# A change to a kernel

A Trainium2 kernel in raw Bass. Each change is traced through the code before it is run; then its result is given, and at the end why.

## The inputs

The reference program's inputs, by name, type and shape:

~~~text
x: float32 [32, 128, 128]
cond_1024: float32 [32, 128]
L0_cond_W: float32 [128, 256]
L0_cond_b: float32 [128]
L0_cond_alpha: float32 [128]
L0_attn_Wq: float32 [128, 128]
L0_attn_bq: float32 [128]
L0_attn_Wk: float32 [128, 128]
L0_attn_bk: float32 [128]
L0_attn_Wv: float32 [128, 128]
L0_attn_bv: float32 [128]
L0_attn_Wo: float32 [128, 128]
L0_attn_bo: float32 [128]
L0_attn_rel_k_emb: float32 [257, 8]
L0_attn_rel_v_emb: float32 [257, 8]
L0_cond2_Wx: float32 [128, 128]
L0_cond2_Wh: float32 [128, 128]
L0_cond2_b: float32 [128]
L0_ffn_router_w: float32 [8, 128]
L0_ffn_expert_w1: float32 [8, 512, 128]
L0_ffn_expert_b1: float32 [8, 512]
L0_ffn_expert_w2: float32 [8, 128, 512]
L0_ffn_expert_b2: float32 [8, 128]
~~~

## The kernel

This version passes the check below. Parts that the changes do not touch are left out, as marked.

~~~python
from contextlib import ExitStack
import concourse.bass as bass
from concourse import mybir
F32 = mybir.dt.float32
U32 = mybir.dt.uint32
I32 = mybir.dt.int32
ALU = mybir.AluOpType
ACT = mybir.ActivationFunctionType
AX = mybir.AxisListType
P = 128
B = 32
T = 128
D = 128
H = 16
DH = D // H
QUAD = 4
NHG = H // QUAD
BANK = 512
E = 8
FF = 512
FC = FF // P
TC = BANK // B
NCH = T // TC
JT = BANK // P
GB = 4
NG = B // GB
N = B * T
NT = N // P
CAP = N + P
NS = 71
NULL = NS - 2 * N // P
MT = NT + 1
REL = 2 * T - 1
LOWEST = -3.0e38
def build(nc, a):
    with ExitStack() as ctx:
        def sb(name, shape, dt=F32):
            return ctx.enter_context(nc.sbuf_tensor(name, shape, dt))
        def sem(name):
            return ctx.enter_context(nc.semaphore(name))
        s2_dram = nc.dram_tensor("s2_scratch", (H * B, T, T), F32).ap()
        ident = sb("ident", [P, P])
        q_all = sb("q_all", [P, B, T])
        wz, wh = sb("wz", [P, D]), sb("wh", [P, D])
        wq, wk, wv, wo = (sb(n, [P, D]) for n in ("wq", "wk", "wv", "wo"))
        wx2, wh2 = sb("wx2", [P, D]), sb("wh2", [P, D])
        cols = sb("cols", [P, 6])
        bv_bc = sb("bv_bc", [P, D])
        leak = sb("leak", [P, 1])
        hs = sb("hs", [P, T, B])
        k_all = sb("k_all", [P, B, T])
        wod, wf = sb("wod", [P, D]), sb("wf", [P, D])
        bias2 = sb("bias2", [P, 1])
        hc = sb("hc", [P, B])
        OT = q_all[:].rearrange("p b t -> p (b t)").rearrange("p (t b) -> p t b", b=B)
        xT = k_all[:].rearrange("p b t -> p (b t)").rearrange("p (t b) -> p t b", b=B)
        TOT = hs[:].rearrange("p t b -> p (t b)").rearrange("p (b h d) -> p b h d", h=H, d=DH)
# ... lines 58 to 64 stand in the diff
        V9 = sba("V9", [P, B, H, DH + 1])
        relv = sba("relv", [P, T, DH])
        scan = ctx.enter_context(ExitStack())
        def sbs(name, shape, dt=F32):
            return scan.enter_context(nc.sbuf_tensor(name, shape, dt))
        xT1 = sbs("xT1", [P, T, B])
        h0 = sbs("h0", [P, B])
        xz = [sbs(f"xz{i}", [P, TC, B, 2]) for i in range(2)]
        gl = sbs("gl", [P, B, 2])
        pre = sbs("pre", [P, B, 2])
        mask = sbs("mask", [P, QUAD])
        RK = sbs("RK", [P, REL])
        QD = [sbs(f"QD{i}", [P, QUAD, QUAD, B]) for i in range(3)]
        SETS = 4
        stage = [sbs(f"s2stage{i}", [P, NHG, QUAD, T]) for i in range(SETS)]
        banks = ctx.enter_context(nc.psum_tensor("banks", [P, 8 * BANK], F32))
        ps = [banks[:, i * BANK:(i + 1) * BANK] for i in range(8)]
# ... lines 82 to 99 left out
        s_kz = sem("key_blocks_cleared")
        s_kb = [sem(f"key_blocks_loaded{i}") for i in range(2)]
# ... lines 102 to 118 left out
        def load_keys(sp, g):
            for h in range(QUAD):
                sp.dma_start(KB[g % 2][h::QUAD, h], k_all[h::QUAD, 4 * g:4 * g + 4, :]).then_inc(s_kb[g % 2], 16)
        s2_in = s2_dram.rearrange("(h p r) q k -> q h p r k", h=H, r=2)
        def load_relative(sp, U):
            b, half = U // 2, U % 2
            src = s2_in[:, b % H:b % H + 1, half * HH:(half + 1) * HH, b // H:b // H + 1, :]
            sp.dma_start(s2t[U % RING][:], src.rearrange("q a p r k -> q (a p r) k")).then_inc(s_s2l[U % RING], 16)
        def values(pe, g, bank):
            for j in range(4):
                mm = pe.matmul(ps[bank][:, j * D:(j + 1) * D], hs[:, :, 4 * g + j], wv[:], start=True, stop=True)
            mm.then_inc(s_vps, 1)
        def copy_values(dve, g, bank):
            dve.wait_ge(s_vps, g + 1)
            dve.tensor_tensor(V9[:, 4 * g:4 * g + 4, :, 0:DH], ps[bank][:].rearrange("p (b h d) -> p b h d", b=4, d=DH),
                              bv_bc[:].rearrange("p (h d) -> p h d", d=DH).unsqueeze(1).broadcast_to([P, 4, H, DH]),
                              ALU.add).then_inc(s_vf, 1)
        def quad(G):
            return slice(QUAD * G, QUAD * G + QUAD)
        with nc.Block() as block:
            @block.sync
            def _(sp):
                for dst, src in ((wz[:], a["wz"]), (wh[:], a["wh"]), (h0[:], a["condT"]), (cols[:], a["cols"])):
                    sp.dma_start(dst, src).then_inc(s_scan_in, 16)
                sp.dma_start(xT1[:, 0:TC, :], a["xT"][:, 0:TC, :]).then_inc(s_x[0], 16)
                sp.dma_start(xz[0][:], a["xz"][:, 0:TC]).then_inc(s_xz[0], 16)
# ... lines 145 to 147 left out
                sp.dma_start(xT1[:, TC:, :], a["xT"][:, TC:, :]).then_inc(s_x[1], 16)
                sp.dma_start(xz[1][:], a["xz"][:, TC:2 * TC]).then_inc(s_xz[1], 16)
# ... lines 150 to 154 left out
                for G in range(NQ):
                    m = (G + 1) // QUAD
                    if (G + 1) % QUAD == 0 and 1 <= m < NCH - 1:
                        sp.wait_ge(s_pre, m * TC)
# ... lines 159 to 171 left out
            def _(pe):
                pe.wait_ge(s_scan_in, 16 * 4)
                def column_products(bank, lo, hi, w, moving, first, last):
                    for c in range(QUAD):
                        at = slice(32 * c, 32 * c + 32)
                        mm = pe.matmul(ps[bank][at, lo:hi], w[:, at], moving, start=first, stop=last,
                                       tile_position=(0, 32 * c), skip_group_check=True)
                    return mm
                def project(w, bank, G):
                    return column_products(bank, 0, QUAD * B, w, hs[:, quad(G), :], True, True)
                def input_sums(G):
                    if G == 0 or G == QUAD:
                        pe.wait_ge(s_x[G // QUAD], 16)
# ... lines 185 to 211 left out
                for t in range(T):
# ... lines 213 to 216 left out
                    column_products(SG % 2, k * B, (k + 1) * B, wh, state(t - 1), False, True).then_inc(s_gpre, 1)
# ... lines 218 to 234 left out
                for g in range(VG // 2):
# ... lines 236 to 240 left out
                    if g == 0:
                        pe.wait_ge(s_qf, NQ)
                        pe.matmul(ps[2][:, 0:D], wod[:], wx2[:], start=True, stop=True)
                        pe.matmul(ps[2][:, D:D + 1], wx2[:], cols[:, 4:5], start=True, stop=True).then_inc(s_wf, 1)
            @block.scalar
            def _(act):
# ... lines 247 to 255 left out
                for t in range(T):
# ... lines 257 to 261 left out
                    act.activation(hs[:, t, :], pre[:, :, 1], ACT.Tanh).then_inc(s_h, 1)
# ... lines 263 to 278 left out
                act.wait_ge(s_kz, 2)
# ... lines 280 to 283 left out
            def _(dve):
                dve.wait_ge(s_scan_in, 16 * 4)
                dve.tensor_scalar(leak[:], cols[:, 1:2], -1.0, 1.0, ALU.mult, ALU.add).then_inc(s_leak, 1)
                def copy_queries(G):
                    sums = ps[2][:, 0:QUAD * B].rearrange("p (t b) -> p t b", b=B)
                    dve.wait_ge(s_qps, G + 1)
                    dve.tensor_scalar(q_all[:, :, quad(G)].rearrange("p b t -> p t b"), sums, cols[:, 2:3], None,
                                      ALU.add).then_inc(s_qf, 1)
                def copy_scores(G, x):
# ... lines 293 to 296 left out
                    lo, hi = parts[x]
                    dve.tensor_copy(stage[G % SETS][:, lo:hi].rearrange("p g q k -> p (g q k)"),
                                    banks[:, (4 + lo) * BANK:(4 + hi) * BANK]).then_inc(s_s2c, 1)
                for t in range(T):
                    SG, k = t // QUAD, t % QUAD
                    G = SG - 2
                    if t % TC == 0:
                        dve.wait_ge(s_xz[t // TC % 2], 16 * (t // TC // 2 + 1))
                    dve.wait_ge(s_gate, t + 1)
                    dve.tensor_tensor_scan(pre[:].rearrange("p b x -> p (b x)"),
                                           xz[t // TC % 2][:, t % TC].rearrange("p b x -> p (b x)"),
                                           gl[:].rearrange("p b x -> p (b x)"), 0.0, ALU.mult, ALU.add)\
# ... lines 309 to 319 left out
                for h in (2, 3):
                    op = dve.tensor_scalar(QD[(NQ - 1) % 3][:, :, h, :],
                                           q_all[:, :, quad(NQ - 1)].rearrange("p b t -> p t b"),
                                           mask[:, h:h + 1], None, ALU.mult)
                op.then_inc(s_qe, 1)
                for G in (NQ - 2, NQ - 1):
                    dve.wait_ge(s_s2, G + 1)
                    dve.wait_ge(s_s2w[G % SETS], 16 * (G // SETS))
                    dve.tensor_copy(stage[G % SETS][:, 0:2].rearrange("p g q k -> p (g q k)"),
                                    banks[:, 4 * BANK:6 * BANK]).then_inc(s_s2e, 1)
# ... lines 330 to 332 left out
                dve.wait_ge(s_wf, 1)
                dve.tensor_copy(wf[:], ps[2][:, 0:D])
                dve.tensor_tensor(bias2[:], ps[2][:, D:D + 1], cols[:, 5:6], ALU.add).then_inc(s_wfc, 1)
            @block.gpsimd
# ... lines 337 to 343 stand in the diff
                    if G >= 3:
                        pool.wait_ge(s_s2, G - 2)
                    for h in range(QUAD if G < NQ - 1 else 2):
                        t = QUAD * (G + 1) + 1 + h // 2
                        if h % 2 == 0 and t < T:
                            pool.wait_ge(s_pre, t + 1)
                        op = pool.tensor_scalar(QD[G % 3][:, :, h, :], q_all[:, :, quad(G)].rearrange("p b t -> p t b"),
                                                mask[:, h:h + 1], None, ALU.mult)
# ... lines 352 to 355 left out
        def column_products(pe, bank, lo, hi, w, moving, first=True, last=True):
            for c in range(QUAD):
                at = slice(32 * c, 32 * c + 32)
                mm = pe.matmul(ps[bank][at, lo:hi], w[:, at], moving, start=first, stop=last,
# ... lines 360 to 367 stand in the diff
            UG = 2 * GB
            NU = NG * UG
            LEAD = 3
            PAIRS = B // 2
            QL = 32
            QJ = T // QL
            JOBS = 4
            JOB_AT = (1, 2, 3, 4)
            PIECE_AT = (5, 6, 8, 9)
# ... lines 377 to 382 stand in the diff
            w1e = sb4("w1e", [P, BANK])
            w2e = sb4("w2e", [P, GBH, QL])
# ... lines 385 to 390 stand in the diff
            s_sub = sem("maxima_subtracted")
            s_tr = sem("scores_transposed")
            s_exp = sem("numerators_ready")
            s_zero = sem("product_bank_cleared")
            s_w1 = sem("value_products_ready")
# ... lines 396 to 402 stand in the diff
            s_w2t = sem("relative_value_products_turned")
            s_w2n = sem("relative_value_products_normalised")
            s_tot = sem("totals_cleared")
            s_acc1 = sem("value_products_added")
            s_acc2 = sem("relative_value_products_added")
# ... lines 408 to 413 stand in the diff
                return 0 if g < 1 else 2 * (min(g, NG) - 1) + (sum(x % 2 == odd and x < s for x in JOB_AT) if g < NG else 0)
            def bank6_jobs(S):
                return max(0, (S - 1) // 2) + relative_jobs(S, 1)
            def w1_copied(b):
                return bank6_jobs(2 * b + 2) + 1
            def pieces_before(S):
                return sum(UG * (g + 1) + x < S for g in range(NG - 1)
                           for x in (PIECE_AT if g < NG - 2 else LAST_PIECE_AT))
            with nc.Block() as block:
                @block.sync
                def _(sp):
                    for U in range(RING // 2, NU):
                        if U >= RING:
                            sp.wait_ge(s_add, U - RING + 1)
                        load_relative(sp, U)
# ... lines 429 to 438 stand in the diff
                        pool.wait_ge(s_add, U + 1)
                        pool.tensor_tensor(sc[U % RING][:], sc[U % RING][:],
                                           mx[U % RING][:].unsqueeze(2).broadcast_to([P, HH, T]), ALU.subtract)\
                            .then_inc(s_sub, 1)
                    def add_value(b):
                        if b == 0:
                            pool.wait_ge(s_tot, 2)
# ... lines 446 to 461 stand in the diff
                    for U in range(LEAD):
                        shift(U)
                    for S in range(NU + 3):
                        if S + LEAD < NU:
# ... lines 466 to 468 left out
                        if S in (2, 3):
                            clear(S - 2)
                        if S >= 4 and S % 2 == 0:
# ... lines 472 to 479 stand in the diff
                        g = b // GB
                        if b % GB == 0:
                            pe.wait_ge(s_kb[g % 2], (g // 2 + 1) * (16 * QUAD))
                        if b:
                            pe.wait_ge(s_add, 2 * b)
                        for j in range(QUAD):
                            mm = pe.matmul(ps[j][:], q_all[32 * j:32 * j + 32, b, :],
                                           KB[g % 2][32 * j:32 * j + 32, :, b % GB, :], start=True, stop=True,
                                           tile_position=(32 * j, 0))
                            if j % 2:
                                mm.then_inc(s_s1, 1)
                    def turn_scores(U):
                        pe.wait_ge(s_sub, U + 1)
                        for x in range(2):
                            if U:
                                pe.wait_ge(s_exp, 2 * U - 1 + x)
                            blocked = ps[4 + x][:].rearrange("p (a q h x) -> p a h q x", a=2, h=2, x=2)
                            for j in range(4):
                                mm = pe.transpose(blocked[:, j // 2, j % 2], sc[U % RING][:, 4 * x + j, :], ident[:])
                            mm.then_inc(s_tr, 1)
                    def value_product(b):
                        S = 2 * b + 2
                        if b % GB == 0:
                            pe.wait_ge(s_vf, b // GB + 1)
                        if b == 0:
                            pe.wait_ge(s_zero, 1)
                        else:
                            pe.wait_ge(s_e6, bank6_jobs(S))
                        pe.wait_ge(s_exp, 2 * S)
                        for h in range(H):
                            i, j = h // QJ, h % QJ
                            bh = b % GB * H + h
                            mm = pe.matmul(ps[6][32 * j:32 * j + DH + 1, i * T:(i + 1) * T], V9[:, b, h, :],
                                           PT[b // GB % 2][:, bh // 2, 0:T // 2, bh % 2, :], start=True, stop=True,
                                           tile_position=(0, 32 * j))
                        mm.then_inc(s_w1, 1)
                    def relative_product(g, k, bank):
                        for ql in range(k * QPJ, (k + 1) * QPJ):
                            for j in range(QJ):
                                q = QL * j + ql
                                mm = pe.matmul(ps[bank][32 * j:32 * j + DH, ql % QPJ * GBH:(ql % QPJ + 1) * GBH],
                                               relv[:, T - 1 - q, :], PT[g % 2][:, :, q // 2, :, q % 2],
                                               start=True, stop=True, tile_position=(0, 32 * j))
                        mm.then_inc(s_w2, 1)
                    def turn_values(b):
                        pe.wait_ge(s_e6, w1_copied(b))
                        if b == 0:
                            pe.wait_ge(s_vf, VG)
                        else:
                            pe.wait_ge(s_wn, b)
# ... lines 530 to 534 left out
                    values(pe, VG // 2, 7)
                    content_scores(1)
                    for S in range(NU + 1):
                        g, s = S // UG, S % UG
                        if (S + LEAD) % 2 == 0 and S + LEAD < NU:
                            content_scores((S + LEAD) // 2)
                        if S < NU:
                            turn_scores(S)
                        if S + 1 < VG // 2:
                            pe.wait_ge(s_vf, VG // 2 + S + 1)
                            values(pe, VG // 2 + 1 + S, 7)
# ... lines 546 to 549 left out
                        if 1 <= g < NG and s in JOB_AT:
                            if s % 2:
                                pe.wait_ge(s_e6, bank6_jobs(S))
                            else:
                                pe.wait_ge(s_wn, (S - 2) // 2)
                            relative_product(g - 1, JOB_AT.index(s), 6 if s % 2 else 7)
                    pe.wait_ge(s_add, NU)
                    for k in range(JOBS):
# ... lines 558 to 578 stand in the diff
                    def scores(U):
                        r = U % RING
                        dve.wait_ge(s_s1, U + 1)
                        dve.wait_ge(s_s2l[r], (U // RING + 1) * 16)
                        if U >= RING:
                            dve.wait_ge(s_tr, (U - RING + 1) * 2)
                        for h in range(HH):
                            op = dve.tensor_tensor_reduce(out=sc[r][:, h, :],
                                                          in0=ps[2 * (U % 2) + h // 4][:, h % 4 * T:(h % 4 + 1) * T],
                                                          in1=s2t[r][:, h, :], scale=1.0, scalar=LOWEST, op0=ALU.add,
                                                          op1=ALU.max, accum_out=mx[r][:, h:h + 1])
                        op.then_inc(s_add, 1)
                    def normalise_values(b):
                        turned = ps[7][:].rearrange("p (h r) -> p h r", r=32)
                        at = rec[:, b * H:(b + 1) * H].unsqueeze(2)
                        dve.wait_ge(s_w1t, b + 1)
                        dve.reciprocal(at, turned[:, :, DH:DH + 1]).then_inc(s_rec, 1)
                        dve.wait_ge(s_rec, b + 1)
                        if b >= 2:
                            dve.wait_ge(s_acc1, b - 1)
                        dve.tensor_tensor(wn[b % 2][:], turned[:, :, 0:DH], at.broadcast_to([P, H, DH]), ALU.mult)\
                            .then_inc(s_wn, 1)
                    def turn_relative(n):
                        if n >= 2:
                            dve.wait_ge(s_acc2, n - 1)
                        dve.transpose(w2q[n % 2][:].rearrange("p h r -> p (h r)"),
                                      w2e[:, n % GB * H:(n % GB + 1) * H, :].rearrange("p h q -> p (h q)"))\
                            .then_inc(s_w2t, 1)
                    for U in range(LEAD):
                        scores(U)
                        if U == 0:
                            copy_values(dve, VG // 2, 7)
                    for S in range(NU + 3):
                        early = 1 <= S // UG < NG and S % UG in JOB_AT
                        if early and S % 2 == 0:
                            normalise_values((S - 4) // 2)
                        if S + LEAD < NU:
                            scores(S + LEAD)
                        if not early and S >= 4 and S % 2 == 0:
                            normalise_values((S - 4) // 2)
                        if S + 1 < VG // 2:
                            copy_values(dve, VG // 2 + 1 + S, 7)
# ... lines 621 to 632 stand in the diff
                    def numerators(U):
                        g, u = U // UG, U % UG
                        pairs = PT[g % 2][:, :, 0:T // 2].rearrange("p a q h x -> p a (q h x)")
                        if u == 0 and g >= 2:
                            act.wait_ge(s_w2, JOBS * (g - 1))
                        for x in range(2):
                            act.wait_ge(s_tr, 2 * U + x + 1)
                            act.activation(pairs[:, 2 * (2 * u + x):2 * (2 * u + x) + 2],
                                           ps[4 + x][:].rearrange("p (a r) -> p a r", a=2), ACT.Exp,
                                           scale=DH ** -0.5).then_inc(s_exp, 1)
                    def copy_relative(g, k, bank, done):
                        act.wait_ge(s_w2, JOBS * g + k + 1)
                        if k == 0 and g >= 1:
                            act.wait_ge(s_w2t, GB * g)
                        act.activation(w2e[:, :, k * QPJ:(k + 1) * QPJ],
                                       ps[bank][:].rearrange("p (q n) -> p n q", n=GBH), ACT.Copy).then_inc(done, 1)
                    for S in range(NU + 1):
                        g, s = S // UG, S % UG
                        if S < NU:
                            numerators(S)
                        if S >= 2 and S % 2 == 0:
                            b = (S - 2) // 2
                            act.wait_ge(s_w1, b + 1)
                            if b:
                                act.wait_ge(s_w1t, b)
# ... lines 658 to 680 stand in the diff
        hops = hops.rearrange("p (v k) -> p v k", k=SEG)
        ones = sb("ones", [P, P])
        pad = sb("pad", [P, E + NULL, D + 1])
        wts = sb("wts", [P, 2, NT])
        tab = sb("tab", [P, 2, NS], I32)
        ends = sb("ends", [P, E], I32)
        gt = sb("gt", [P, E, MT])
# ... lines 688 to 691 left out
        begun = sb("begun", [P, NCH + 1, E])
        fresh = sb("fresh", [P, SEG])
        passed = sb("passed", [P, SEG])
        shift = sb("shift", [P, SEG])
        jumps = [sb(f"jumps{i}", [P, 2, n + 2]) for i, n in enumerate((E, SEG))]
        value = sb("value", [P, 2])
        spread = sb("spread", [P, 2, P])
        rows = [sb(f"rows{i}", [P, 2 * JT, D + 1]) for i in range(2)]
# ... lines 700 to 708 left out
        both = sb("both", [P, JT, E])
        exs = sb("exs", [P, 2, JT, E])
        er = sb("er", [P, 2, JT])
        pos = sb("pos", [P, JT, E])
        offs = sb("offs", [P, JT + 1, E])
        slotf = sb("slotf", [P, 2, JT])
        s_xrow = sem("residual_rows_loaded")
# ... lines 716 to 722 stand in the diff
        s_pad = sem("padding_rows_ready")
        s_null = sem("unused_tiles_written")
        s_lg = sem("logits_ready")
        s_rt = sem("state_rows_ready")
# ... lines 727 to 749 left out
        assert NA <= (2 * CA * BANK - E * (P - 1)) // P and NB >= 2 * N // P + E - 1 - NA
        def tiles_until(c):
            return 2 * (max(c, CA - 1) + 1) * BANK // P + E - 1
        def before(m, j):
            return h2[m % 2][:, j - 1, :] if j else h2[1 - m % 2][:, TC - 1, :] if m else hc[:]
        def chunks(step):
            for m in range(NCH + 1):
                step(m, m < NCH, m >= 1)
        xr = [sb(f"xr{i}", [P, D + 1]) for i in range(RX)]
        yr = [sb(f"yr{i}", [P, D]) for i in range(RX)]
# ... lines 760 to 787 left out
        RY = 4
        yb = [sb(f"yb{i}", [P, 2, JT, D]) for i in range(RY)]
# ... lines 790 to 798 left out
        assert all(COMBINE + JT * c >= loaded_behind(c) - RX + 4 for c in range(NCH - 1))
# ... lines 800 to 804 left out
        def scatter_step(c, k):
            return (c + 1) * TC + 11 + 2 * k
        behind_scan = [(NCH - 2, k) for k in range(2 * JT) if scatter_step(NCH - 2, k) >= T]
        left_over = behind_scan + [(NCH - 1, k) for k in range(2 * JT)]
        scatter_tiles = dict(zip((1, 2, 4, 5, 7, 9, 11, 13, 15, 17, 19, 21, 23), left_over, strict=True))
        assert scatter_tiles[9] == (NCH - 1, 0) and scatter_step(NCH - 3, 2 * JT - 1) < T
# ... lines 811 to 817 stand in the diff
                sp.wait_ge(s_null, 16)
                for e in range(E):
                    sp.wait_ge(s_h2, (e // 2 + 1) * TC + 1)
                    sp.dma_start(w1a[:, e], a["w1b1"][:, e]).then_inc(s_win, 16)
# ... lines 822 to 826 left out
                def load(t):
                    i, k = t // RX, t % RX
                    first = sp.value_load(tab[0:1, 1, t:t + 1], min_val=0, max_val=E * CAP + (NULL - 1) * P)
# ... lines 830 to 839 left out
                def store(c, sums, lo=0, hi=JT):
                    sp.wait_ge(s_sum, sums)
                    sp.dma_start(rows_out[c][:, lo:hi], x1r[:, c * JT + lo:c * JT + hi, :]).then_inc(s_out, 16)
                for t in range(NS):
                    if t == NA:
                        sp.wait_ge(s_fill, 16 * E)
                        for o in range(2):
                            sp.wait_ge(s_sc[o], NCH // 2 * 16 * 2 * JT)
# ... lines 848 to 853 left out
                    for c in range(NCH - 1):
# ... lines 855 to 858 left out
                for c in range(NCH - 1):
# ... lines 860 to 863 left out
                load_outputs(NCH - 1)
                for c in range(NCH - 1):
                    if COMBINE + JT * (c + 1) >= NS:
                        store(c, c + 1)
                store(NCH - 1, NCH, 0, JT // 2)
                store(NCH - 1, NCH + 1, JT // 2, JT)
                sp.wait_ge(s_out, 16 * (NCH + 1))
            @block.tensor
            def _(pe):
                def step(m, scan_on, route_on):
                    r, o = m % 2, 1 - m % 2
                    if not scan_on:
                        pe.wait_ge(s_h2, T + 1)
                    if m == 1:
                        pe.wait_ge(s_init, 1)
                    for j in range(TC):
# ... lines 880 to 886 stand in the diff
                                inputs_of_scan2(pe, m + 1, wf, OT, 4 * (j - 11), 4, False)
                            if j in (0, 1, 10, 15):
                                k = (0, 1, 10, 15).index(j)
                                if k == 0 and m >= 2:
                                    pe.wait_ge(s_x1r, m - 1)
                                outputs = OT[:, m * TC + 4 * k:m * TC + 4 * k + 4, :].rearrange("p t b -> p (t b)")
                                mm = column_products(pe, 6 - m % 2, k * P, (k + 1) * P, outputs, wo[:])
                                if k == JT - 1:
                                    mm.then_inc(s_y, 1)
                        if scan_on and j in (5, 9, 13):
                            if j == 5 and m == 0:
                                pe.wait_ge(s_rin, 16)
                            if j == 5 and 1 <= m < NCH - 1:
                                pe.wait_ge(s_ea, m)
                            if j == 5 and m == NCH - 1:
# ... lines 902 to 907 left out
                        def rows_of(k):
                            mm = column_products(pe, at_rt, k * P, (k + 1) * P, states(o, k), ident[:])
# ... lines 910 to 915 left out
                        if 2 <= j < 2 + JT:
                            if scan_on:
                                rows_of(j - 2)
                            elif j == 2:
# ... lines 920 to 926 stand in the diff
                    return h2[r][:].rearrange("p t b -> p (t b)")[:, k * P:(k + 1) * P]
                def logits(c, k):
                    mm = column_products(pe, 2 if c < NCH - 1 else 7, k * E, (k + 1) * E, states(c % 2, k), rwT[:])
                    if k == JT - 1:
                        mm.then_inc(s_lg, 1)
                def positions(c, bank, lo):
                    pe.wait_ge(s_sel, c + 1)
                    chosen = both[:].rearrange("p j e -> p (j e)")
                    column_products(pe, bank, lo, lo + JT * E, upper, chosen)
                    column_products(pe, bank, lo + JT * E, lo + 2 * JT * E, ones, chosen).then_inc(s_pos, 1)
# ... lines 937 to 943 left out
                def turn(i, k, s):
                    pe.wait_ge(s_xr[k % RX], i * 16 + 16)
                    pe.wait_ge(s_xt, s + 1)
                    pe.transpose(ps[k % 2][:, 0:P], xr[k % RX][:, 0:D], ident[:]).then_inc(s_tx, 1)
# ... lines 948 to 958 left out
                def step(i, k, s, has_next, has_second):
# ... lines 960 to 963 left out
                    if isinstance(s, int) and s == 4:
                        positions(NCH - 1, 7, JT * E)
# ... lines 966 to 970 left out
                    for f in range(FC):
                        mm = pe.matmul(ps[4 + k % 2][:, 0:D], hid[k % 2][:, f, :], w2b[k % 2][:, f * D:(f + 1) * D],
# ... lines 973 to 976 left out
            def _(act):
                act.sem_inc(s_h2, 1)
                def step(m, scan_on, route_on):
                    r = m % 2
                    for j in range(TC):
# ... lines 982 to 988 stand in the diff
                            act.activation(ex[:], lg[:], ACT.Exp).then_inc(s_eb, 1)
                chunks(step)
                act.preload_act_table_set("gelu_and_others")
# ... lines 992 to 1001 left out
                def weights(k, s):
# ... lines 1003 to 1005 left out
                    act.activation(w1b[k % 2][:].unsqueeze(1), w1a[:, bass.ds(e, 1), :], ACT.Copy).then_inc(s_w1, 1)
# ... lines 1007 to 1018 left out
                act.wait_ge(s_ea, NCH)
                act.activation(ex[:], lg[:], ACT.Exp).then_inc(s_eb, 1)
            @block.gpsimd
            def _(pool):
                pool.wait_ge(s_rin, 16)
                pool.memset(ones[:], 1.0)
                pool.memset(pad[:, :, 0:D], 0.0)
                pool.tensor_copy(pad[:, :, D].bitcast(U32), padid[:]).then_inc(s_pad, 1)
# ... lines 1027 to 1047 left out
                def step(i, k, s, has_next, has_second):
# ... lines 1049 to 1052 left out
                    if isinstance(s, int) and s in scatter_tiles:
                        c, n = scatter_tiles[s]
                        if (c, n) == (NCH - 1, 0):
                            pool.wait_ge(s_slot, NCH + 1)
# ... lines 1057 to 1061 left out
            def _(dve):
                dve.sem_inc(s_slot, 1)
                dve.wait_ge(s_rin, 16)
# ... lines 1065 to 1067 left out
                dve.tensor_copy(offs[:, 0, :], ebase[:]).then_inc(s_init, 1)
                dve.wait_ge(s_init, 1)
                def add_rows(m):
                    at = x1r[:, m * JT:(m + 1) * JT, :]
                    dve.tensor_tensor(at, at, bo_bc[:].unsqueeze(1).broadcast_to([P, JT, D]), ALU.add).then_inc(s_bo, 1)
                    dve.wait_ge(s_y, m + 1)
                    dve.wait_ge(s_bo, m + 1)
                    dve.tensor_tensor(at, ps[6 - m % 2][:].rearrange("p (j d) -> p j d", d=D), at, ALU.add).then_inc(s_x1r, 1)
# ... lines 1076 to 1084 left out
                def tile_values(i):
                    tlink(dve.tensor_reduce(value[:], jumps[i][:], AX.X, ALU.add))
                    dve.tensor_tensor(spread[:], ident[:].unsqueeze(1).broadcast_to([P, 2, P]),
                                      value[:].unsqueeze(2).broadcast_to([P, 2, P]), ALU.mult).then_inc(s_val, 1)
# ... lines 1089 to 1143 left out
                def choose(c, bank, part):
# ... lines 1145 to 1157 left out
                    if part == 2:
# ... lines 1159 to 1162 left out
                        dve.tensor_tensor(both[:], sel[:, 0], sel[:, 1], ALU.add).then_inc(s_sel, 1)
                def state_rows(c, bank, part):
                    to = rows[c % 2]
# ... lines 1166 to 1173 left out
                def slots(c, bank, lo, part):
                    if part == 0:
                        dve.wait_ge(s_pos, c + 1)
                        totals = ps[bank][:, lo + JT * E:lo + 2 * JT * E].rearrange("p (j e) -> p j e", e=E)
                        for j in range(JT):
                            link(c, dve.tensor_tensor(offs[:, j + 1, :], offs[:, j, :], totals[:, j, :], ALU.add))
                    if part == 1:
                        link(c, dve.tensor_tensor(pos[:], ps[bank][:, lo:lo + JT * E].rearrange("p (j e) -> p j e", e=E),
                                                  offs[:, 0:JT, :], ALU.add))
                        dve.tensor_copy(offs[:, 0, :], offs[:, JT, :])
                        link(c, dve.tensor_tensor(exs[:], sel[:], pos[:].unsqueeze(1).broadcast_to([P, 2, JT, E]), ALU.mult))
                    if part == 2:
                        dve.tensor_reduce(slotf[:], exs[:], AX.X, ALU.add).then_inc(s_slotf, 1)
                        dve.wait_ge(s_slotf, c + 1)
                        dve.tensor_copy(slotu[c % 2][:], slotf[:].rearrange("p x j -> p (x j)")).then_inc(s_slot, 1)
                def weights(c):
                    dve.wait_ge(s_eb, c + 1)
                    dve.tensor_reduce(small[:, 0, :], ex[:], AX.X, ALU.add)
                    link(c, dve.tensor_tensor(exs[:], sel[:], ex[:].unsqueeze(1).broadcast_to([P, 2, JT, E]), ALU.mult))
                    link(c, dve.tensor_reduce(er[:], exs[:], AX.X, ALU.add))
                    link(c, dve.tensor_tensor(small[:, 1, :], er[:, 0], er[:, 1], ALU.add))
                    link(c, dve.scalar_tensor_tensor(out=small[:, 2, :], in0=small[:, 0, :], scalar=1e-9,
                                                     in1=small[:, 1, :], op0=ALU.mult, op1=ALU.add))
                    link(c, dve.reciprocal(small[:, 3, :], small[:, 2, :]))
                    op = dve.tensor_tensor(wts[:, :, c * JT:(c + 1) * JT], er[:],
                                           small[:, 3, :].unsqueeze(1).broadcast_to([P, 2, JT]), ALU.mult)
                    if c == NCH - 1:
                        link(c, op)
                def step(m, scan_on, route_on):
# ... lines 1203 to 1206 left out
                    c = m - 1
                    k[0] = 0
                    for part in range(3):
                        choose(c, 2, part)
# ... lines 1211 to 1217 stand in the diff
                    count(begun[:, c + 1, :], 0, ALU.is_gt, lambda op: link(c, op))
                    assert k[0] == VLINKS, k
                    if c == CA - 1:
                        early_table(0)
# ... lines 1222 to 1229 left out
                def route_last(s):
                    c = NCH - 1
# ... lines 1232 to 1237 left out
                    elif s < 8:
                        slots(c, 7, JT * E, s - 5)
# ... lines 1240 to 1259 left out
                def add_choices(c, part, last):
                    held = yb[c % RY]
# ... lines 1262 to 1279 left out
                for s in range(NS):
# ... lines 1281 to 1293 left out
                    dve.tensor_tensor(yr[slot][:], ps[4 + s % 2][:, 0:D], w2b[s % 2][:, FC * D:], ALU.add).then_inc(s_yr, 1)
# ... lines 1295 to 1353 left out
~~~

## The check

Each version is built for the chip and then run in the instruction-level simulator with its race detector on. The run must end, and the outputs must be finite and agree with the reference within bounds. A version can fail by a data race, a semaphore race, a deadlock, NaN or inf, wrong values, a read of memory that it has not written, or a refusal by the build. The simulator fills memory that was never written with NaN and refuses most reads of bytes that still belong to an earlier tile.

## Change 1, to the kernel above

~~~diff
--- before.py
+++ after.py
@@ -58,7 +58,8 @@
         att = ctx.enter_context(ExitStack())
         def sba(name, shape, dt=F32):
             return att.enter_context(nc.sbuf_tensor(name, shape, dt))
-        KB = [sba(f"KB{i}", [P, QUAD, QUAD, T]) for i in range(2)]
+        kb_home = sb("kb_home", [P, 2, QUAD * QUAD * T])
+        KB = [kb_home[:, i].rearrange("p (h b t) -> p h b t", h=QUAD, b=QUAD) for i in range(2)]
         HH = H // 2
         RING = 4
         s2t = [sba(f"s2t{i}", [P, HH, T]) for i in range(RING)]
@@ -337,7 +338,7 @@
             def _(pool):
                 pool.memset(V9[:, :, :, DH:], 1.0)
                 for i in range(2):
-                    pool.memset(KB[i][:], 0.0).then_inc(s_kz, 1)
+                    pool.memset(kb_home[:, i], 0.0).then_inc(s_kz, 1)
                 pool.wait_ge(s_att_in, 16 * 4)
                 def block_queries(G):
                     pool.wait_ge(s_qf, G + 1)
@@ -360,8 +361,16 @@
                                tile_position=(0, 32 * c), skip_group_check=True)
             return mm
         def inputs_of_scan2(pe, m, w, columns, lo, n, first):
-            return column_products(pe, m % 2, lo * B, (lo + n) * B, w,
+            return column_products(pe, SB[m % 2], lo * B, (lo + n) * B, w,
                                    columns[:, m * TC + lo:m * TC + lo + n, :], first and lo == 0, False)
+        SEG = NCH * E
+        widths = {"rwT": E, "upper": P, "iota": E, "ebase": E, "marks": E * MT, "hops": 2 * SEG, "turns": 2,
+                  "padid": E + NULL, "destf": 2 * JT, "bo": D}
+        packed = kb_home[:].rearrange("p i x -> p (i x)")[:, 0:sum(widths.values())]
+        s_rin = sem("router_inputs_loaded")
+        s_xc = sem("later_inputs_loaded_again")
+        XT0 = 2 * TC
+        SB = (4, 1)
         with ExitStack() as st4:
             def sb4(name, shape, dt=F32):
                 return st4.enter_context(nc.sbuf_tensor(name, shape, dt))
@@ -377,6 +386,9 @@
             LAST_PIECE_AT = (5, 6, 7, 7)
             QPJ = QL // JOBS
             GBH = GB * H
+            XT_AT = (NU - 6, NU - 4)
+            LAST = (B - 4, B - 2, B - 3, B - 1)
+            TOT_BANKS = (5, 6, 7, 0, 1, 2, 3, 5)
             PT = [sb4(f"PT{i}", [P, GBH // 2, T // 2 + 1, 2, 2]) for i in range(2)]
             sc = [sb4(f"sc{i}", [P, HH, T]) for i in range(RING)]
             mx = [sb4(f"mx{i}", [P, HH]) for i in range(RING)]
@@ -385,6 +397,8 @@
             w2q = [sb4(f"w2q{i}", [P, H, 32]) for i in range(2)]
             wn = [sb4(f"wn{i}", [P, H, DH]) for i in range(2)]
             rec = sb4("rec", [P, B * H])
+            last_turned = [w2q[0], w2q[1]] + [sc[i][:].rearrange("p h k -> p (h k)")[:, 0:H * 32]
+                                              .rearrange("p (h r) -> p h r", r=32) for i in range(2)]
             s_xb = sem("inputs_loaded_again")
             s_s1 = sem("content_scores_ready")
             s_add = sem("scores_summed_and_maxima_ready")
@@ -396,7 +410,6 @@
             s_w2 = sem("relative_value_products_ready")
             s_e6 = sem("product_bank_copied")
             s_e7 = sem("second_product_bank_copied")
-            s_e2 = sem("last_relative_products_copied")
             s_w1t = sem("value_products_turned")
             s_rec = sem("reciprocals_ready")
             s_wn = sem("value_products_normalised")
@@ -408,6 +421,8 @@
             s_tt = sem("attention_outputs_turned")
             s_ot = sem("attention_outputs_copied")
             s_otd = sem("attention_outputs_copied_by_vector")
+            s_lastn = sem("last_relative_products_normalised")
+            s_accd = sem("last_relative_products_added")
             s_in = sem("first_inputs_of_scan2_ready")
             def relative_jobs(S, odd):
                 g, s = S // UG, S % UG
@@ -429,10 +444,15 @@
                         if U % UG == UG // 2 and 0 < U // UG < NG - 1:
                             sp.wait_ge(s_s1, UG * (U // UG))
                             load_keys(sp, U // UG + 1)
-                    for i in range(2):
-                        sp.wait_ge(s_kb[i], NG // 2 * 16 * QUAD)
-                    sp.dma_start(xT[:], a["xT"]).then_inc(s_xb, 16)
-                    sp.wait_ge(s_xb, 16)
+                        if U in XT_AT:
+                            m = XT_AT.index(U)
+                            for i in range(2):
+                                sp.wait_ge(s_kb[i], NG // 2 * 16 * QUAD)
+                            sp.dma_start(xT[:, m * TC:(m + 1) * TC, :], a["xT"][:, m * TC:(m + 1) * TC, :]).then_inc(s_xb, 16)
+                    sp.wait_ge(s_s1, NU)
+                    sp.dma_start(packed, a["packed"]).then_inc(s_rin, 16)
+                    sp.wait_ge(s_xb, 16 * len(XT_AT))
+                    sp.wait_ge(s_rin, 16)
                 @block.gpsimd
                 def _(pool):
                     def shift(U):
@@ -446,16 +466,18 @@
                         pool.wait_ge(s_wn, b + 1)
                         pool.wait_ge(s_acc2, pieces_before(2 * b + 4))
                         pool.tensor_tensor(TOT[:, b], TOT[:, b], wn[b % 2][:], ALU.add).then_inc(s_acc1, 1)
-                    def add_relative(n, values):
+                    def add_relative(p, values, n=None, held=None):
+                        n = p if n is None else n
+                        held = w2q[p % 2] if held is None else held
                         to = TOT[:, n % 2 * H:(n % 2 + 1) * H, n // 2, :]
-                        turned = w2q[n % 2][:, :, 0:DH]
-                        pool.wait_ge(s_w2t, n + 1)
+                        turned = held[:, :, 0:DH]
+                        pool.wait_ge(s_w2t, p + 1)
                         pool.wait_ge(s_rec, n + 1)
                         pool.tensor_tensor(turned, turned, rec[:, n * H:(n + 1) * H].unsqueeze(2)
                                            .broadcast_to([P, H, DH]), ALU.mult).then_inc(s_w2n, 1)
-                        pool.wait_ge(s_w2n, n + 1)
+                        pool.wait_ge(s_w2n, p + 1)
                         pool.wait_ge(s_acc1, values)
-                        pool.tensor_tensor(to, to, w2q[n % 2][:, :, 0:DH], ALU.add).then_inc(s_acc2, 1)
+                        pool.tensor_tensor(to, to, turned, ALU.add).then_inc(s_acc2, 1)
                     def clear(i):
                         at = slice(i * B // 2, (i + 1) * B // 2)
                         pool.memset(TOT[:, at], 0.0).then_inc(s_tot, 1)
@@ -472,8 +494,8 @@
                             add_value((S - 4) // 2)
                         for n in range(pieces_before(S), pieces_before(S + 1)):
                             add_relative(n, min((S - 4) // 2 + 1, B))
-                    for n in range(GB * (NG - 1), GB * NG):
-                        add_relative(n, B)
+                    for i in range(GB - 1):
+                        add_relative(B - GB + i, B, LAST[i], last_turned[i])
                 @block.tensor
                 def _(pe):
                     def content_scores(b):
@@ -558,21 +580,28 @@
                         relative_product(NG - 1, k, k)
                         if k == 0:
                             turn_values(B - 1)
-                    pe.wait_ge(s_e2, JOBS)
-                    pe.wait_ge(s_xb, 16)
+                    pe.wait_ge(s_exp, 2 * NU)
+                    pe.wait_ge(s_xb, 16 * len(XT_AT))
                     inputs_of_scan2(pe, 0, wx2, xT, 0, TC, True)
                     pe.wait_ge(s_acc1, B)
-                    pe.wait_ge(s_acc2, B)
+                    pe.wait_ge(s_acc2, B - 2)
+                    pe.wait_ge(s_e6, w1_copied(B - 1))
+                    pe.wait_ge(s_wn, B)
                     for c in range(NG):
-                        if c >= 4:
-                            pe.wait_ge(s_otd if c % 2 else s_ot, c // 2 - 1)
-                        turned = ps[4 + c % 4][:].rearrange("p (t b) -> p b t", b=GB)
+                        if c == 3:
+                            pe.wait_ge(s_w2t, B)
+                        if c == NG // 2:
+                            pe.wait_ge(s_acc2, B - 1)
+                            pe.wait_ge(s_accd, 1)
+                        if c == NG - 1:
+                            pe.wait_ge(s_ot, 1)
+                        turned = ps[TOT_BANKS[c]][:].rearrange("p (t b) -> p b t", b=GB)
                         for j in range(GB):
                             mm = pe.transpose(turned[:, j], TOT[:, GB * c + j].rearrange("p h d -> p (h d)"), ident[:])
                         mm.then_inc(s_tt, 1)
                     pe.wait_ge(s_otd, NG // 2)
                     pe.wait_ge(s_ot, NG // 2)
-                    inputs_of_scan2(pe, 0, wf, OT, 0, TC, False).then_inc(s_in, 1)
+                    inputs_of_scan2(pe, 0, wf, OT, 0, 4, False).then_inc(s_in, 1)
                 @block.vector
                 def _(dve):
                     dve.memset(ps[6][:], 0.0).then_inc(s_zero, 1)
@@ -621,12 +650,25 @@
                         for n in range(pieces_before(S), pieces_before(S + 1)):
                             dve.wait_ge(s_e7, relative_jobs(UG * (n // GB + 1) + UG - 1, 0))
                             turn_relative(n)
-                    dve.wait_ge(s_e2, JOBS)
-                    for n in range(GB * (NG - 1), GB * NG):
-                        turn_relative(n)
+                    dve.wait_ge(s_w2, JOBS * NG)
+                    products = banks[:, 0:JOBS * BANK].rearrange("p (q n) -> p n q", n=GBH)
+                    for i in range(GB):
+                        if i < 2:
+                            dve.wait_ge(s_acc2, B - GB - 1 + i)
+                        n = LAST[i]
+                        dve.transpose(last_turned[i][:], products[:, n % GB * H:(n % GB + 1) * H, :]).then_inc(s_w2t, 1)
+                    n = LAST[-1]
+                    held = last_turned[-1][:, :, 0:DH]
+                    dve.wait_ge(s_w2t, B)
+                    dve.tensor_tensor(held, held, rec[:, n * H:(n + 1) * H].unsqueeze(2).broadcast_to([P, H, DH]), ALU.mult)\
+                        .then_inc(s_lastn, 1)
+                    dve.wait_ge(s_lastn, 1)
+                    dve.wait_ge(s_acc1, B)
+                    to = TOT[:, n % 2 * H:(n % 2 + 1) * H, n // 2, :]
+                    dve.tensor_tensor(to, to, held, ALU.add).then_inc(s_accd, 1)
                     for c in range(1, NG, 2):
                         dve.wait_ge(s_tt, c + 1)
-                        dve.tensor_copy(OT[:, :, GB * c:GB * (c + 1)], ps[4 + c % 4][:].rearrange("p (t b) -> p t b", b=GB))\
+                        dve.tensor_copy(OT[:, :, GB * c:GB * (c + 1)], ps[TOT_BANKS[c]][:].rearrange("p (t b) -> p t b", b=GB))\
                             .then_inc(s_otd, 1)
                 @block.scalar
                 def _(act):
@@ -658,23 +700,17 @@
                             act.activation(w1e[:], ps[6][:], ACT.Copy).then_inc(s_e6, 1)
                         if 1 <= g < NG and s in JOB_AT:
                             copy_relative(g - 1, JOB_AT.index(s), 6 if s % 2 else 7, s_e6 if s % 2 else s_e7)
-                    for k in range(JOBS):
-                        copy_relative(NG - 1, k, k, s_e2)
                     for c in range(0, NG, 2):
                         act.wait_ge(s_tt, c + 1)
-                        act.activation(OT[:, :, GB * c:GB * (c + 1)], ps[4 + c % 4][:].rearrange("p (t b) -> p t b", b=GB),
+                        act.activation(OT[:, :, GB * c:GB * (c + 1)], ps[TOT_BANKS[c]][:].rearrange("p (t b) -> p t b", b=GB),
                                        ACT.Copy).then_inc(s_ot, 1)
         att.close()
-        SEG = NCH * E
         x1r = sb("x1r", [P, NT, D])
         xg_dram = nc.dram_tensor("expert_inputs", (E * CAP + NULL * P, D + 1), F32).ap()
         yg_dram = nc.dram_tensor("expert_outputs", (2 * N + (E + NULL) * P, D), F32).ap()
         h2 = [sb(f"h2_{i}", [P, TC, B]) for i in range(2)]
         w1a = sb("w1a", [P, E, FF + FC])
         w2all = sb("w2all", [P, E, FC * D + D])
-        widths = {"rwT": E, "upper": P, "iota": E, "ebase": E, "marks": E * MT, "hops": 2 * SEG, "turns": 2,
-                  "padid": E + NULL, "destf": 2 * JT, "bo": D}
-        packed = sb("packed", [P, sum(widths.values())])
         rwT, upper, iota, ebase, marks, hops, turns, padid, destf, bo_bc = (
             packed[:, sum(list(widths.values())[:i]):sum(list(widths.values())[:i + 1])] for i in range(len(widths)))
         marks = marks.rearrange("p (e m) -> p e m", m=MT)
@@ -716,7 +752,6 @@
         s_bo = sem("output_bias_added")
         s_y = sem("output_projection_ready")
         s_x1r = sem("residual_rows_ready")
-        s_rin = sem("router_inputs_loaded")
         s_win = sem("expert_weights_loaded")
         s_r = sem("scan2_sums_ready")
         s_h2 = sem("scan2_state_ready")
@@ -811,7 +846,7 @@
         with nc.Block() as block:
             @block.sync
             def _(sp):
-                sp.dma_start(packed[:], a["packed"]).then_inc(s_rin, 16)
+                sp.dma_start(xT[:, XT0:, :], a["xT"][:, XT0:, :]).then_inc(s_xc, 16)
                 sp.dma_start(x1r[:], a["xrow"]).then_inc(s_xrow, 16)
                 sp.wait_ge(s_pad, 1)
                 sp.dma_start(xg_dram[E * CAP:, :].rearrange("(n p) w -> p n w", p=P), pad[:, E:, :]).then_inc(s_null, 16)
@@ -880,7 +915,11 @@
                         if scan_on:
                             t = m * TC + j
                             pe.wait_ge(s_h2, t + 1)
-                            column_products(pe, r, j * B, (j + 1) * B, wh2, before(m, j), False, True).then_inc(s_r, 1)
+                            column_products(pe, SB[r], j * B, (j + 1) * B, wh2, before(m, j), False, True).then_inc(s_r, 1)
+                            if m == 0 and j < 3:
+                                inputs_of_scan2(pe, 0, wf, OT, 4 * (j + 1), 4, False)
+                            if m == 1 and j == 6:
+                                pe.wait_ge(s_xc, 16)
                             if 6 <= j < 10 and m + 1 < NCH:
                                 inputs_of_scan2(pe, m + 1, wx2, xT, 4 * (j - 6), 4, True)
                             if 11 <= j < 15 and m + 1 < NCH:
@@ -920,7 +959,7 @@
                                 for k in range(JT):
                                     rows_of(k)
                         if j == 7 and scan_on:
-                            positions(c, 4, 0)
+                            positions(c, 0, 0)
                         if j == 15 and scan_on and c == CA:
                             table_rows(0)
                 def states(r, k):
@@ -982,7 +1021,7 @@
                         if scan_on:
                             t = m * TC + j
                             act.wait_ge(s_r, t + 1)
-                            act.activation(h2[r][:, j, :], ps[r][:, j * B:(j + 1) * B], ACT.Tanh,
+                            act.activation(h2[r][:, j, :], ps[SB[r]][:, j * B:(j + 1) * B], ACT.Tanh,
                                            bias=bias2[:]).then_inc(s_h2, 1)
                         if route_on and scan_on and j == 5:
                             act.wait_ge(s_ea, m)
@@ -1211,7 +1250,7 @@
                     for part in range(2):
                         state_rows(c, 3, part)
                     for part in range(3):
-                        slots(c, 4, 0, part)
+                        slots(c, 0, 0, part)
                     if c == CA:
                         early_table(1)
                     weights(c)
~~~

### Trace

1. The hunks, in order.
- KB becomes two views of `kb_home` [P, 2, 2048], held on `ctx`; the memsets now name `kb_home[:, i]`.
- Scan 2 uses banks `SB = (4, 1)`. `packed` lies in `kb_home`; `s_rin` is created earlier; `s_xc` is new.
- New constants are `XT_AT`, `LAST` and `TOT_BANKS`. `last_turned` uses w2q[0..1] and the starts of sc[0..1]. `s_e2` goes; `s_lastn` and `s_accd` arrive.
- Sync loads xT chunks 0 and 1 early, then `packed`. Pool's `add_relative` takes p, n and held, and does three of the last four pieces.
- PE turns TOT through banks 5,6,7,0,1,2,3,5 and makes only columns 0:4 of the wf product. DVE transposes banks 0..3 directly and adds n=31. ACT loses four copies.
- The last block loads xT from t=32, does the rest of the wf product at m=0, j<3, and moves positions and slots to bank 0.

2. Constants: TC=16, NCH=8, NG=8, UG=8, NU=64, RING=4, JOBS=4. `packed` has width 8+128+8+8+264+128+2+15+8+128 = 697 floats, inside the 4096 of `kb_home`. `kb_home` is made just before the first `sba`, where KB stood, so closing `att` frees only tensors made after it. About 13.6 KB stay occupied in the last phase; many tensors there are left out, so no total can be formed.

3. Is `kb_home` overwritten while keys are still read? Sync waits `s_s1 >= NU`. Each content_scores increments after j=1 and j=3, so b=31 brings 64, and PE matmuls complete in order. The packed DMA follows the last KB read. The end-of-block `sp.wait_ge(s_rin, 16)` covers its readers. Closed.

4. Is xT written over k_all too soon? `XT_AT = (58, 60)`. The last load_keys is at U=52 (g=7). Sync then waits both `s_kb` at 4*64 = 256, which is four groups each, fully landed. The writes cover floats 0..511 and 512..1023. PE waits `s_xb` for 32, both DMAs. Chunk 2 onward lands under `s_xc`; PE waits for it at m=1, j=6, directly before its first read of t=32. Closed.

5. The last relative products: `relative_product(NG - 1, k, k)` fills banks 0..3. DVE waits `s_w2 >= 32`, which is 4 jobs for 8 groups. With q in 0..31 and n in 0..63, bank k, column (ql%8)*64+n is flat 64*ql+n, so `(q n)` matches. Partitions 8..31 of each quadrant hold older full-height content scores, which are finite, and only 0:DH of the turned result is used. The transpose takes a 3-D PSUM source [P,16,32] and writes SBUF. VectorE may read PSUM; whether the builder accepts the 3-D transpose is not stated by the Trainium skill.

6. Slots of `last_turned`: i=0 waits `s_acc2 >= 27`, so n=26 has left w2q[0]; i=1 waits 28, so n=27 has left w2q[1]. sc[0] and sc[1] were last read by PE for U=60 and 61, before the increment of `s_w2` to 32. `s_w2t` was 28 and becomes 32. Pool waits p+1 = 29, 30, 31. Closed.

7. Accumulation: Pool does n=28,30,29 and DVE n=31. Even n touches TOT b 0..15, odd n b 16..31. PE waits `s_acc2 >= 30` for c=0..3, so 28 and 30 are in. For c>=4 it waits 31 and `s_accd`. DVE's n=31 writes head 15 and Pool's n=29 head 14, and value additions are finished by `s_acc1 >= B`. Closed.

8. TOT banks: bank 5 follows `s_exp >= 128`; bank 6 follows `w1_copied(31)`; bank 7 follows `s_wn >= 32`; banks 0..3 follow `s_w2t >= 32`. The second use of bank 5 (c=7) waits `s_ot >= 1`, the copy of c=0. Bank 4 holds the scan sums and is in none of these. Closed.

9. The split wf product arithmetically: the block before does `inputs_of_scan2(pe, 0, wf, OT, 0, 4, False)`, columns 0..127 of bank 4. At m=0: j=0 adds columns 128..255, j=1 adds 256..383, j=2 adds 384..511. State column j=4 starts at 128 and comes after the addition at j=0. All start flags are False, so sums accumulate on the wx2 product. Values agree.

10. Does the split put PE and another engine in one bank at once? At m=0, j=0, PE issues `column_products(pe, SB[r], j * B, ..., before(m, j), False, True).then_inc(s_r, 1)`, bank 4. ACT waits `s_r >= 1` and runs `act.activation(h2[r][:, j, :], ps[SB[r]][:, j * B:(j + 1) * B], ACT.Tanh, ...)`, a read of bank 4 over all 128 partitions.
PE's next statement is `inputs_of_scan2(pe, 0, wf, OT, 4 * (j + 1), 4, False)` with m=0, so bank `SB[0]` = 4, all four quadrants, columns 128..255. No wait stands between the increment and these matmuls. The next wait, `s_h2 >= 2`, comes only at j=1, after them.
So an ACT read and TensorE writes overlap in the same bank and the same quadrants, at disjoint columns.

11. Do disjoint columns close it? The Trainium skill's page "PSUM — Partial Sum Buffer" says a different address in the same bank and quadrant still collides, and that accesses must be guarded by bank and quadrant rather than by address. Four 128-column products are issued just as ACT is released. The same happens at j=1 and j=2.

12. Is this separation otherwise kept? For m+1 the inputs go to the other bank of `SB`. value_product waits `s_e6` before bank 6, turn_scores waits `s_exp` per bank, and even relative jobs wait `s_wn` for bank 7. The old code finished all of wf for chunk 0 before the scan block. The new lines break that separation.

13. Remaining places: positions and slots share bank 0 through `s_pos` and lie apart from scan banks 4 and 1. The early expert `turn` into ps[0] depends on left-out waits, so it stays open. Chunk 2's inputs enter bank 4 at m=1, j=6, after `s_h2` has covered all of chunk 0.

14. Weighing: the unordered pair in bank 4 at m=0, j=0..2 is met on every schedule as the scan starts. The 3-D transpose operand and the phase's space are only possible faults. The doubt left is whether the detector judges PSUM by bank or by bytes; by bytes this pair would be clean. The forecast is a PSUM bank conflict between PE's wf matmuls and ACT's Tanh read.

Verdict before the run: it fails with a data race (chance of passing: 36 in 100).

### Result

The version failed with a data race.

~~~text
PsumBankConflict: PSUM bank conflict (core 0): Activation READ(banks) and the earlier PE WRITE(banks) both use PSUM bank 4, partitions 0-31, and nothing orders them: the earlier instruction is PE instruction #3791 and engine Activation is only synchronized with PE instructions through #3790.
Prior Instruction I-9535 :  PE Matmult out=[dt.float32@banks_set+2176:[[4096, 32], [1, 128]]] in=[dt.float32@q_all_set+128:[[4096, 128], [1, 128]], dt.float32@wf_set:[[128, 128], [1, 32]]] start_tensor_calc=False stop_tensor_calc=False tile_size=(128, 32) tile_position=(0, 0) 
Current Instruction I-11737 : ACT Activation wait:S[scan2_sums_ready]>=1 out=[dt.float32@h2_0_set:[[512, 128], [1, 32]]] in=[dt.float32@banks_set+2048:[[4096, 128], [1, 32]], dt.float32@bias2_set:[[1, 128], [1, 1]], 1, 0] func=ActivationFunctionType.Tanh  update:S[scan2_state_ready]++1
~~~

## Trying a fix

Step 10 found this fault. PE instruction #3791 is the first wf matmul, start 2176 (bank 4, column 128). I-11737, the Tanh at start 2048, waits `scan2_sums_ready` >= 1, which covers PE instructions only through #3790. Placing each wf part between the `s_h2` wait and the incrementing product supplies both orders.

~~~diff
--- before.py
+++ after.py
@@ -916,7 +916,7 @@
                             t = m * TC + j
                             pe.wait_ge(s_h2, t + 1)
-                            column_products(pe, SB[r], j * B, (j + 1) * B, wh2, before(m, j), False, True).then_inc(s_r, 1)
                             if m == 0 and j < 3:
                                 inputs_of_scan2(pe, 0, wf, OT, 4 * (j + 1), 4, False)
+                            column_products(pe, SB[r], j * B, (j + 1) * B, wh2, before(m, j), False, True).then_inc(s_r, 1)
                             if m == 1 and j == 6:
                                 pe.wait_ge(s_xc, 16)
~~~

The wait for `s_h2` puts each wf part after the previous Tanh read of bank 4, and the following `s_r` increment puts it before the next one. No count changes, no wait is added, and columns 128, 256 and 384 are still filled before their states use them. The main risk is a hidden second fault: the expert `turn` into bank 0 after the DVE reads in `slots` rests on left-out waits. That risk is moderate. Chance of passing: 82 in 100.

The patched version passed the check.

The run confirms that the patched version passes the check; it was not run on a chip. The patch cures the fault and keeps the split: three wf parts stay in the scan block. It gives up their overlap with the Tanh reads of the same steps, which the bank rule forbids anyway. The forecast's risk about `turn` and `slots` rested on left-out waits, and the check reported nothing there.

## Why change 1 failed

The rule that decides the case is the Trainium skill's, in its PSUM page: two engines must be kept apart by bank and quadrant, not by address. Before the change, the whole wf product of chunk 0 was issued ahead of the scan block, so every `s_r` increment came after it. By that page a chip would be harmed too if the accesses overlap: an error is raised and colliding reads mostly return wrong data.

The trace in hindsight. The forecast was right. Steps 10 and 11 decided it, and both hold.

Step 14's doubt, whether the detector judges "by bank or by bytes", is settled: by bank. The 3-D transpose operand of step 5 and the space of step 2 also stand in the patched version, so the check accepts both. Step 13 left the early expert `turn` into ps[0] open because it rests on left-out waits; the pass raised no complaint about it.

To carry over. When matmuls are moved behind a semaphore increment that releases another engine to read or write PSUM, check whether they write the same bank and quadrant as that access, even at other columns. If they do, they must either come before the increment or wait until that access is done.
